# A change to a kernel

A Trainium2 kernel in raw Bass. Each change is traced through the code before it is run; then its result is given, and at the end why.

## The inputs

From the reference program:

~~~python
kernel_name = 'mk_gnn_resnorm_d2_gnn_r16_554ca6'
~~~

The reference program's inputs, by name, type and shape:

~~~text
x: float32 [6250, 256]
src: int32 [100000]
dst: int32 [100000]
edge_type_3: int32 [100000]
node_type_4: int32 [6250]
L0_gnn_W: float32 [256, 256]
L1_gnn_W_Q: float32 [3, 4, 8, 32, 32]
L1_gnn_W_K: float32 [3, 4, 8, 32, 32]
L1_gnn_W_V: float32 [3, 4, 8, 32, 32]
L1_gnn_W_E: float32 [3, 3, 8, 32, 32]
L1_gnn_mu: float32 [3, 8, 3]
L1_gnn_Wo: float32 [3, 256, 256]
L1_gnn_bo: float32 [3, 256]
L1_gnn_ln1_g: float32 [3, 256]
L1_gnn_ln1_b: float32 [3, 256]
L1_gnn_ln2_g: float32 [3, 256]
L1_gnn_ln2_b: float32 [3, 256]
L1_gnn_w1: float32 [3, 256, 1024]
L1_gnn_b1: float32 [3, 1024]
L1_gnn_w2: float32 [3, 1024, 256]
L1_gnn_b2: float32 [3, 256]
L1_gnn_out_g: float32 [256]
L1_gnn_out_b: float32 [256]
~~~

## The kernel

This version passes the check below. Parts that the changes do not touch are left out, as marked.

~~~python
import concourse.bass as bass
from concourse import mybir
from contextlib import ExitStack
F32 = mybir.dt.float32
I32 = mybir.dt.int32
BF16 = mybir.dt.bfloat16
U8 = mybir.dt.uint8
ALU = mybir.AluOpType
ACT = mybir.ActivationFunctionType
AX = mybir.AxisListType
PE_ENGINE = mybir.EngineType.PE
DVE_ENGINE = mybir.EngineType.DVE
ACT_ENGINE = mybir.EngineType.Activation
P = 128
N, E, D = 6250, 100000, 256
LAYERS, HEADS, HD = 3, 8, 32
# ... lines 17 to 22 left out
TILES = 16
DUOS = TILES // 2
NT = 832
BLOCKS = NT // TILES
PAIRS = NT // 2
RING = 16
TURNS = PAIRS // RING
ROUNDS = BLOCKS // 2
assert E // P + WINDOWS <= NT and N <= TYPE_STEP and NPAD < NOWHERE and NT % (2 * TILES) == 0 and TURNS % 2 == 0 and ROUNDS == TURNS
CHUNKS = -(-(NT + 1) // P)
GROUP = 2 * P
BIG = 3.0e38
FLOOR = -1.0e9
EPS = 1e-5
SOFT_EPS = 1e-10
UHEAD = HD + 1
# ... lines 39 to 45 stand in the diff
LOTS = 2 * 55
GCN_WORDS = 2 * LOT
GCN_LOTS = 2 * 54
PROJ = 2 + EDGE_TYPES
REC_PEN, REC_FIRST, REC_LAST, REC_CROSS = 0, 129, 257, 385
CROSS = 2 * TILES + 1
REC_CARRY = REC_CROSS + 2 * CROSS
REC = REC_CARRY + 1
def need(eng, sem, value):
    if isinstance(value, int) and value <= 0:
        return
    eng.wait_ge(sem, value)
def need_apart(eng, sem, value):
    if isinstance(value, int) and value <= 0:
# ... lines 60 to 65 left out
    nc.all_engine_barrier()
IN_RANGE = "windows are clamped to 0..WINDOWS-1 where the words are computed"
def load_words(nc, row, engine, start, tops):
    _, words = nc.values_load_multi_w_load_instructions(
# ... lines 70 to 76 stand in the diff
SEED = 0x5F3759DF
def reciprocal_sqrt(v, value, root, bits, half, done, count):
    at = [count]
    def then(inst):
        at[0] += 1
        inst.then_inc(done, 1)
        v.wait_ge(done, at[0])
    then(v.tensor_single_scalar(bits, value.bitcast(I32), 1, ALU.arith_shift_right))
    then(v.tensor_scalar(root.bitcast(I32), bits, -1.0, float(SEED), ALU.mult, ALU.add))
    for _ in range(3):
        then(v.tensor_tensor(half, value, root, ALU.mult))
        then(v.scalar_tensor_tensor(out=half, in0=half, scalar=-0.5, in1=root, op0=ALU.mult, op1=ALU.mult))
        then(v.scalar_tensor_tensor(out=root, in0=half, scalar=1.5, in1=root, op0=ALU.add, op1=ALU.mult))
class Shared:
    pass
def constants(nc, g):
    with ExitStack() as ctx:
# ... lines 94 to 99 left out
        cleared = ctx.enter_context(nc.semaphore("const_cleared"))
# ... lines 101 to 103 left out
        with nc.Block() as block:
# ... lines 105 to 117 left out
            def _(pool):
# ... lines 119 to 123 left out
                nc.gpsimd.affine_select(out=g.tile_hot[:], in_=g.tile_hot[:], compare_op=ALU.is_ge, fill=0.0,
                                        base=0, pattern=[[-HEADS, TILES]], channel_multiplier=1).then_inc(made, 1)
# ... lines 126 to 132 left out
            def _(v):
# ... lines 134 to 139 left out
                v.tensor_single_scalar(diff[:], diff[:], HEADS - 1, ALU.bitwise_and).then_inc(masks, 1)
                v.wait_ge(masks, 1)
                v.tensor_single_scalar(g.same_head[:], diff[:], 0, ALU.is_equal).then_inc(masks, 1)
# ... lines 143 to 148 left out
                for k in range(NODE_TYPES):
                    v.tensor_scalar(g.type_hot[:, :, k], type_col[:], float(k), None, ALU.is_equal)
        end_phase(nc, [made, masks, cleared, loaded, turned])
def index_tiles(nc, g):
    with ExitStack() as ctx:
        def sb(name, shape, dt=F32):
            return ctx.enter_context(nc.sbuf_tensor(name, shape, dt))
        def sem(name):
            s = ctx.enter_context(nc.semaphore(name))
# ... lines 158 to 163 stand in the diff
        HIST = 2 * TILES
        raw = sb("ix_raw", [P, 3, CHUNKS, P], I32)
        pack = sb("ix_pack", [P, CHUNKS, P])
        low_bits = sb("ix_low_bits", [P, CHUNKS, P], I32)
# ... lines 168 to 172 left out
        first = sb("ix_first", [P, 1])
        probe = sb("ix_probe", [P, 1], I32)
        probed_rows = sb("ix_probed_rows", [P, P], I32)
# ... lines 176 to 187 left out
        wrow = sb("ix_wrow", [P, CHUNKS * P])
        shift_bits = sb("ix_shift_bits", [P, len(SHIFTS), CHUNKS], I32)
        base_row = sb("ix_base_row", [P, CHUNKS], I32)
        listed = sb("ix_listed", [P, CHUNKS, 2 * P])
        unpacked = sb("ix_unpacked", [P, CHUNKS, P], I32)
        type_i = sb("ix_type_i", [P, CHUNKS, P], I32)
# ... lines 194 to 200 left out
        hot = sb("ix_hot", [P, 2, HIST, P], BF16)
        cols = sb("ix_cols", [P, 2, HIST - MORE])
        dist = sb("ix_dist", [P, 2, HIST - MORE, P])
        deg_cols = sb("ix_deg_cols", [P, CHUNKS * P])
# ... lines 205 to 211 stand in the diff
        low_ready, low_counted, probe_ready, probed, end_ready, end_spread = (
            sem("ix_low_ready"), sem("ix_low_counted"), sem("ix_probe_ready"), sem("ix_probed"), sem("ix_end_ready"),
            sem("ix_end_spread"))
# ... lines 215 to 223 left out
            sem("ix_deg_turned"), sem("ix_deg_rows_ready"), sem("ix_deg_ready"), sem("ix_scales_ready"))
        x_in, scaled, scaled_too, key_row_ready, stored = (
            sem("ix_x_in"), sem("ix_scaled"), sem("ix_scaled_too"), sem("ix_key_row_ready"), sem("ix_stored"))
# ... lines 227 to 233 stand in the diff
        rest = E % P
        with nc.Block() as block:
            @block.sync
            def _(sp):
# ... lines 238 to 256 left out
                sp.dma_start(g.x_d[N:N + P, :], g.zeros[:, 0:D]).then_inc(stored, 16)
                sp.dma_start(g.x_d[N + P:NPAD, :], g.zeros[0:NPAD - N - P, 0:D]).then_inc(stored, 16)
# ... lines 259 to 279 left out
            def _(t):
# ... lines 281 to 307 left out
                t.wait_ge(degs_copied, NT // HIST)
# ... lines 309 to 324 left out
            def _(act):
# ... lines 326 to 328 left out
                def hots(r, b):
# ... lines 330 to 336 left out
                    act.activation(hot[:, b, MORE:HIST], dist[:, b], ACT.Relu, bias=1.0, scale=-1.0).then_inc(hot_made_too, 1)
# ... lines 338 to 345 left out
                act.copy(deg_rows[:, 512:lists], ps[:, 5, 0:lists - 512]).then_inc(deg_rows_ready, 1)
# ... lines 347 to 357 left out
            def _(v):
                steps = [0]
                def then(inst):
                    steps[0] += 1
                    inst.then_inc(vec, 1)
                    v.wait_ge(vec, steps[0])
# ... lines 364 to 375 left out
                v.tensor_tensor(low[:], sample_f[:, :, None].to_broadcast(shape), limit_row[:, None, :].to_broadcast(shape),
                                ALU.is_lt).then_inc(low_ready, 1)
# ... lines 378 to 380 left out
                v.scalar_tensor_tensor(out=pack[:], in0=pack[:], scalar=float(P), in1=low_bits[:], op0=ALU.mult, op1=ALU.add).then_inc(packed, 1)
                v.wait_ge(low_counted, 1)
                then(v.tensor_scalar(first[0:WINDOWS], ps[0:WINDOWS, 0, K_COL], -1.0, 0.0, ALU.add, ALU.max))
                v.tensor_copy(probe[:], first[:]).then_inc(probe_ready, 1)
# ... lines 385 to 413 left out
                v.tensor_single_scalar(base_row[:], base[:], 7, ALU.arith_shift_right).then_inc(base_ready, 1)
# ... lines 415 to 434 left out
                for c in range(CHUNKS):
                    v.tensor_tensor(place[:, c, :], low_bits[:, c, :], spare[:, c, :], ALU.add).then_inc(place_ready, 1)
                v.wait_ge(wrow_spread, 1)
                v.tensor_copy(wrow[:], ps[:, 4:6, :].rearrange("p b c -> p (b c)")[:, 0:lists]).then_inc(wrow_copied, 1)
                v.wait_ge(wrow_copied, 1)
                def hots(r, b):
                    need(v, hot_used, r - 1)
                    tiles = g.minus_place[:, bass.ds(HIST * r, MORE)]
                    v.tensor_tensor(hot[:, b, 0:MORE], tiles[:, :, None].to_broadcast([P, MORE, P]),
                                    g.minus_iota[:, None, :].to_broadcast([P, MORE, P]), ALU.is_equal).then_inc(hot_made, 1)
                def degs(r, b):
                    v.wait_ge(hot_used, r + 1)
                    v.tensor_copy(deg_cols[:, bass.ds(HIST * r, HIST)], ps[:, (1, 6)[b], 0:HIST]).then_inc(degs_copied, 1)
# ... lines 448 to 474 left out
                for k in range(0, WINDOWS // CHUNK, 2):
                    rows = x_rows[:, k * CHUNK:(k + 1) * CHUNK, :]
                    v.tensor_tensor(rows, rows, g.dis[:, k * CHUNK:(k + 1) * CHUNK, None].to_broadcast([P, CHUNK, D]),
                                    ALU.mult).then_inc(scaled, 1)
                then(v.tensor_tensor(spare[:], place[:], tv[:, WIN_P, :, None].to_broadcast([P, CHUNKS, P]), ALU.add))
                then(v.scalar_tensor_tensor(out=key_row[:], in0=spare[:], scalar=1.0, in1=valid[:], op0=ALU.add, op1=ALU.mult))
# ... lines 481 to 498 stand in the diff
                    count = min(lots - skip - (turn > 0), (NT + LOT) // LOT)
                    whole_row = row[part:part + 1, 0:NT + LOT].rearrange("p (b u) -> p b u", u=LOT)
                    v.tensor_scalar(words[:, skip:skip + count, word + turn:word + LOT], whole_row[:, 0:count, 0:LOT - turn],
                                    float(factor), float(offset), ALU.mult, ALU.add)
# ... lines 503 to 520 stand in the diff
        r = 2 * i + half
        first = isinstance(r, int) and r == 0
        nc.gpsimd.tensor_copy(stage[:, half, :], idx[:, bass.ds(2 * RING * r, 2 * RING)]).then_inc(staged, 1)
        need_apart(pool, staged, r + 1)
        for k in range(RING):
            if not first:
                for sem in used:
                    need_apart(pool, sem, RING * (r - 1) + k + 1)
            for j in range(2):
                fetch(k, j, stage[:, half, 2 * k + j:2 * k + j + 1])
# ... lines 531 to 535 left out
GCN_EVAC = 3
def gcn_edges(nc, g):
    with ExitStack() as ctx:
        def sb(name, shape, dt=F32):
            return ctx.enter_context(nc.sbuf_tensor(name, shape, dt))
        def sem(name):
            s = ctx.enter_context(nc.semaphore(name))
            sems.append(s)
            return s
        sems = []
        rows = sb("gc_rows", [P, RING * 2 * D])
        stage = sb("gc_stage", [P, 2, 2 * RING], I32)
# ... lines 548 to 551 left out
        staged, placed, hot_ready, summed, evacuated, cleared = (
# ... lines 553 to 563 left out
        ends_ready, crossed, vec, rec_ready, stored = (
# ... lines 565 to 567 left out
        flat = g.ps[:].rearrange("p b c -> p (b c)")
        with nc.Block() as block:
            @block.sync
            def _(sp):
                def load_keys(i):
                    for b in range(2):
                        tiles = g.key_d[bass.ds(2 * TILES * i + TILES * b, TILES), :]
                        sp.dma_start(kt[:, b, :], tiles[:, None, :].to_broadcast([TILES, HEADS, P])).then_inc(keys_in[b], 16)
                def store_hots(i, b):
                    blk = 2 * i + b
# ... lines 578 to 607 left out
            def _(act):
                def evacuate(n, j, words, w):
# ... lines 610 to 614 left out
                    act.copy(dest, source).then_inc(evacuated, 1)
# ... lines 616 to 637 left out
            def _(t):
                def clear(bank):
                    return t.matmul(bank, g.zeros_b[:, 0:P], g.zeros_b[:, 0:D], start=True, stop=True, skip_group_check=True)
                def turn(i):
                    for k in range(RING):
# ... lines 643 to 656 left out
                        for j in range(2):
                            mm = t.matmul(at[j], hot[:, k, j, :], rows[:, (2 * k + j) * D:(2 * k + j + 1) * D],
                                          start=False, stop=True, skip_group_check=True)
                            if j == 1:
                                mm.then_inc(summed, 1)
                            need(t, evacuated, 2 * n + j)
                            clear(after[j])
                        if k == AT_CROSS:
                            t.wait_ge(ends_ready, i + 1)
                            t.matmul(g.ps[:, CROSS_BANK, 0:2 * CROSS], g.same_head[:], ends[:].rearrange("p q c -> p (q c)"),
                                     start=True, stop=True).then_inc(crossed, 1)
# ... lines 668 to 674 left out
            def _(v):
# ... lines 676 to 679 left out
                def tile_ends(i):
                    for b in range(2):
                        v.wait_ge(keys_in[b], 16 * i + 16)
                    own = g.tile_hot[:, None, :].to_broadcast([P, 2, TILES])
# ... lines 684 to 689 left out
                    v.tensor_copy(last_key[:], kt[:, 1, P - 1:P]).then_inc(ends_ready, 1)
                def record(i):
                    signals = [SIGNALS * i + 2]
                    def then(inst):
                        signals[0] = signals[0] + 1
                        inst.then_inc(vec, 1)
                        v.wait_ge(vec, signals[0])
                    before = g.before[:, bass.ds(2 * i, 2)]
# ... lines 698 to 703 left out
                    v.wait_ge(crossed, i + 1)
# ... lines 705 to 717 left out
                def make_hot(i, k):
# ... lines 719 to 726 left out
                    v.tensor_tensor(hot[:, k], place[:, 2 * k:2 * k + 2, None].to_broadcast([P, 2, P]),
                                    g.minus_iota[:, None, :].to_broadcast([P, 2, P]), ALU.is_equal).then_inc(hot_ready, 1)
# ... lines 729 to 794 left out
def gcn_nodes(nc, g):
    with ExitStack() as ctx:
        def sb(name, shape, dt=F32):
            return ctx.enter_context(nc.sbuf_tensor(name, shape, dt))
        def sem(name):
            s = ctx.enter_context(nc.semaphore(name))
            sems.append(s)
            return s
# ... lines 803 to 817 left out
        with nc.Block() as block:
# ... lines 819 to 827 left out
            def _(pool):
                def emit(n, b, i):
                    if real(n):
                        sums = g.sums[:, bass.ds(2 * UROW * n + UROW, 2 * UROW)].rearrange("p (w c) -> p w c", w=2)
# ... lines 832 to 879 left out
def project(nc, g, layer):
    with ExitStack() as ctx:
        def sb(name, shape, dt=F32):
            return ctx.enter_context(nc.sbuf_tensor(name, shape, dt))
        def sem(name):
            s = ctx.enter_context(nc.semaphore(name))
            sems.append(s)
            return s
# ... lines 888 to 914 left out
        with nc.Block() as block:
            @block.sync
            def _(sp):
# ... lines 918 to 921 left out
                sp.dma_start(mu[:].rearrange("p h t -> p (h t)"),
                             g.mu[bass.ds(layer, 1)].rearrange("a h t -> a (h t)")
                             .to_broadcast([P, HEADS * EDGE_TYPES])).then_inc(k_in, 16)
                def store(i):
                    for b in range(2):
# ... lines 927 to 930 left out
                        sp.dma_start(rows[:, :, D:SLOT],
                                     vs[:, b].rearrange("p h e -> p (h e)")[:, None, :]
                                     .to_broadcast([P, EDGE_TYPES, UROW])).then_inc(stored[b], 16)
# ... lines 934 to 1018 left out
            def _(pool):
                nc.gpsimd.memset(vs[:, :, :, HD:UHEAD], 1.0).then_inc(ones_set, 1)
# ... lines 1021 to 1035 left out
            def _(v):
                v.wait_ge(k_in, 16 * (NODE_TYPES + 2))
                v.tensor_scalar(mu[:], mu[:], float(HD) ** -0.5, None, ALU.mult).then_inc(mu_scaled, 1)
# ... lines 1039 to 1050 left out
                for half in range(2):
                    shape = [P, 4, EDGE_TYPES, HD]
                    d = v.tensor_tensor(w[:, 4 * half:4 * half + 4, 2:PROJ, :],
                                        ps[:, 2 + half, 0:4 * EDGE_TYPES * HD].rearrange("p (h t e) -> p h t e", h=4, t=EDGE_TYPES),
                                        mu[:, 4 * half:4 * half + 4, :, None].to_broadcast(shape), ALU.mult)
# ... lines 1056 to 1063 left out
LAG_SCORE = 3
LAG_WEIGH = 14
LAG_SUM = 15
LAG_EVAC = 31
# ... lines 1068 to 1074 stand in the diff
        def sb(name, shape):
            return ctx.enter_context(nc.sbuf_tensor(name, shape, F32))
        self.wo = sb("nw_wo", [P, 2, D])
        self.w1 = sb("nw_w1", [P, 2, HIDDEN])
# ... lines 1079 to 1082 left out
def attention_edges(nc, g, layer, nw):
    with ExitStack() as ctx:
        def sb(name, shape, dt=F32):
            return ctx.enter_context(nc.sbuf_tensor(name, shape, dt))
        def sem(name):
            s = ctx.enter_context(nc.semaphore(name))
            sems.append(s)
            return s
        sems = []
        kv = sb("at_kv", [P, 2 * RING, SLOT])
        stage = sb("at_stage", [P, 2, 2 * RING], I32)
        prod = sb("at_prod", [P, 2, GROUP * 2])
        wv = sb("at_wv", [P, WRING, 2, UROW])
        hot = sb("at_hot", [P, HRING, 2, P])
        hot_t = sb("at_hot_t", [P, HRING, 2, P])
        hot8 = sb("at_hot8", [P, 2, DUOS, GROUP], U8)
        hot_t8 = sb("at_hot_t8", [P, 2, DUOS, GROUP], U8)
        rec = sb("at_rec", [P, 2, REC])
        score = sb("at_score", [P, 2, TILES, HEADS])
        weight = sb("at_weight", [P, 2, TILES, HEADS])
# ... lines 1103 to 1107 left out
        ends_max = sb("at_ends_max", [P, 2, 2])
        fall = sb("at_fall", [P, 1])
        fall_row = sb("at_fall_row", [P, P])
# ... lines 1111 to 1116 stand in the diff
        staged = sem("at_staged")
# ... lines 1118 to 1127 stand in the diff
        landed_before = 32 * TURNS * (layer + 1)
        def soft(at, width):
            return ps[:, SOFT_BANK, at:at + width]
        SCORES_AT, ENDS_AT, FADE_AT = 0, P, 176
        def steps(i, emit):
            for k in range(RING):
                def at(lag, k=k):
                    n = RING * i + (k - lag)
                    if isinstance(n, int) and not 0 <= n < PAIRS:
# ... lines 1137 to 1149 stand in the diff
            with eng.Fori(2, TURNS) as i:
                turn(i)
            turn(TURNS)
        def block_words(part, engine, i, k, tops):
            return load_words(nc, g.tab[part:part + 1], engine, 4 * WORDS * i + (k // LOT_DUOS) * WORDS, tops)
        with nc.Block() as block:
            @block.sync
            def _(sp):
                def load_columns(i, b):
                    blk = 2 * i + b
                    need_apart(sp, t_cast, DUOS * (blk - 1))
                    sp.dma_start(hot_t8[:, b].rearrange("p u e -> p (u e)"),
                                 g.hot_t_d[bass.ds(blk, 1)].rearrange("b p c -> (b p) c")).then_inc(hot_t_in[b], 16)
                def load_rows(i, b):
                    blk = 2 * i + b
                    need_apart(sp, h_cast, DUOS * (blk - 1))
                    sp.dma_start(hot8[:, b].rearrange("p u e -> p (u e)"),
                                 g.hot_d[bass.ds(blk, 1)].rearrange("b p c -> (b p) c")).then_inc(hot_in[b], 16)
                def load_record(i, b):
                    blk = 2 * i + b
                    need_apart(sp, tops_ready, blk - 1)
                    sp.dma_start(rec[:, b, :], g.rec_d[bass.ds(blk, 1)].rearrange("b p r -> (b p) r")).then_inc(rec_in[b], 16)
# ... lines 1172 to 1181 left out
                for k, dram in enumerate((g.bo, g.ln1_g, g.ln1_b, g.b2, g.ln2_g, g.ln2_b)):
                    sp.dma_start(nw.rows[:, k, :], dram[bass.ds(layer, 1), :].to_broadcast([P, D])).then_inc(nw.loaded, 16)
# ... lines 1184 to 1192 left out
            def _(pool):
# ... lines 1194 to 1197 left out
                gather_tiles(nc, pool, g.idx_kv, stage, staged, (weighed, weighed_too), fetch)
            @block.scalar
            def _(act):
                def evacuate(t, words, w, first_of_block=None):
                    source, dest = flat[:, bass.ds(words[w], UROW)], g.sums[:, bass.ds(words[LOT + w], UROW)]
# ... lines 1203 to 1209 stand in the diff
                def emit(k, at, i, words):
                    if k % LOT_DUOS == 0:
                        words[:] = block_words(64, ACT_ENGINE, i, k, EVAC_TOPS)
                    u, w = k % DUOS, 2 * (k % LOT_DUOS)
                    if now := at(LAG_EVAC // 2 + 1):
                        n, slot, turn = now
                        evacuate(2 * n + 1, words, w)
                    if now := at(LAG_WEIGH):
                        n, slot, turn = now
                        par, place = divmod(slot, DUOS)
                        if place == 0:
                            act.wait_ge(hot_in[par], 16 * turn + 16)
                        need(act, summed, 2 * (n - HRING + 1))
                        act.copy(hot[:, slot % HRING].rearrange("p j e -> p (j e)"), hot8[:, par, place, :]).then_inc(h_cast, 1)
                    if now := at(LAG_EVAC // 2):
                        n, slot, turn = now
                        evacuate(2 * n, words, w + 1, 2 * turn + slot // DUOS if slot % DUOS == 0 else None)
                    if now := at(0):
                        n, slot, turn = now
                        b = slot // DUOS
                        if u == 0:
                            act.wait_ge(hot_t_in[b], 16 * turn + 16)
                        need(act, q_ready, n - HRING + 1)
                        act.copy(hot_t[:, slot % HRING].rearrange("p j e -> p (j e)"), hot_t8[:, b, u, :]).then_inc(t_cast, 1)
# ... lines 1234 to 1240 stand in the diff
                                       ACT.Exp).then_inc(weights_ready, 1)
                    if now := at(LAG_WEIGH):
                        n, slot, turn = now
                        par, place = divmod(slot, DUOS)
                        if place == 0:
                            act.wait_ge(weights_ready, 2 * turn + par + 1)
                        need(act, summed, 2 * (n - WRING + 1))
                        for j in range(2):
                            d = act.activation(wv[:, slot % WRING, j, SPLIT * UHEAD:UROW], kv[:, 2 * slot + j, D + SPLIT * UHEAD:SLOT], ACT.Copy,
                                               scale=weight[:, par, 2 * place + j, SPLIT:HEADS])
# ... lines 1251 to 1256 left out
                evacuate(NT, words, LOT - 1)
            @block.tensor
            def _(t):
                def clear(bank):
                    return t.matmul(bank, g.zeros_b[:, 0:P], g.zeros_b[:], start=True, stop=True, skip_group_check=True)
                def emit(k, at, i, words):
# ... lines 1263 to 1265 left out
                    if now := at(LAG_SUM):
                        n, slot, turn = now
                        own = [flat[:, bass.ds(words[LOT + w + j], UROW)] for j in range(2)]
                        following = [flat[:, bass.ds(words[2 * LOT + w + j], UROW)] for j in range(2)]
                        for ap in own + following:
                            t.lower_ap(ap)
# ... lines 1272 to 1279 stand in the diff
                            need(t, evacuated, 2 * n + j)
                            clear(following[j])
                    if now := at(LAG_Q):
                        n, slot, turn = now
                        q_rows = [g.sums[:, bass.ds(words[w + j], D)] for j in range(2)]
                        for ap in q_rows:
                            t.lower_ap(ap)
                        t.wait_ge(t_cast, n + 1)
                        need(t, multiplied, n - QRING + 1)
                        for j in range(2):
                            mm = t.matmul(ps[:, slot % QRING, j * D:(j + 1) * D], hot_t[:, slot % HRING, j, :], q_rows[j],
                                          start=True, stop=True)
                        mm.then_inc(q_ready, 1)
                    if blk := soft_block(i, k, SOFT_TURN):
                        b, par = blk
                        t.wait_ge(scored, DUOS * (b + 1))
                        need(t, weights_ready, b)
                        t.transpose(soft(SCORES_AT, P), score[:, par].rearrange("p t h -> p (t h)"),
                                    g.ident[:]).then_inc(scores_turned, 1)
                    if blk := soft_block(i, k, SOFT_CROSS):
                        b, par = blk
                        t.wait_ge(ends_ready, b + 1)
                        t.matmul(soft(ENDS_AT, CROSS), g.same_head[:], ends[:], start=True, stop=True).then_inc(crossed, 1)
                    if blk := soft_block(i, k, SOFT_OUT):
                        b, par = blk
                        t.wait_ge(tops_ready, b + 1)
                        t.matmul(soft(FADE_AT, HEADS), fall_row[:], g.ident[:, 0:HEADS], start=True, stop=True)
                        t.matmul(soft(SCORES_AT, P), g.ident[:], score[:, par].rearrange("p t h -> p (t h)"),
                                 start=True, stop=False)
                        t.matmul(soft(SCORES_AT, P), top_all[:], g.minus_ident[:],
                                 start=False, stop=True).then_inc(lowered, 1)
# ... lines 1311 to 1313 left out
                for bank in range(SUM_BANKS):
                    d = clear(ps[:, SUM_BANK + bank, 0:UROW])
                d.then_inc(cleared, 1)
# ... lines 1317 to 1325 stand in the diff
                        v.wait_ge(g.landed[slot], landed_before + 32 * turn + 32)
                        keys = kv[:, 2 * slot:2 * slot + 2, 0:D]
                        v.tensor_tensor(prod[:, slot % 2].rearrange("p (j c) -> p j c", j=2),
                                        ps[:, slot % QRING, :].rearrange("p (j c) -> p j c", j=2), keys,
                                        ALU.mult).then_inc(multiplied, 1)
                    if across:
                        b, par = across
                        v.wait_ge(crossed, b + 1)
                        need(v, lowered, b)
                        shape = [P, 2, CROSS]
                        v.tensor_tensor(seen[:], soft(ENDS_AT, CROSS)[:, None, :].to_broadcast(shape),
                                        rec[:, par, REC_CROSS:REC_CARRY].rearrange("p (k c) -> p k c", k=2),
                                        ALU.add).then_inc(softened, 1)
                    if weigh_now:
                        n, slot, turn = weigh_now
                        par, w = divmod(slot, DUOS)
                        if w == 0:
                            v.wait_ge(weights_ready, 2 * turn + par + 1)
# ... lines 1344 to 1348 left out
                    if maxima:
                        b, par = maxima
                        v.wait_ge(scores_turned, b + 1)
                        v.wait_ge(rec_in[par], 8 * (b - par) + 16)
                        need(v, crossed, b)
                        v.tensor_tensor(ends[:, CROSS - 1:CROSS], g.tile_hot[:, TILES - 1:TILES],
                                        ends_max[:, 1 - par, 1:2], ALU.mult)
                        v.tensor_scalar(floor[:], soft(SCORES_AT, P), FLOOR, None, ALU.max).then_inc(softened, 1)
                    if across:
                        b, par = across
                        v.wait_ge(softened, 7 * b + 5)
                        v.tensor_reduce(ends_max[:, par, :], seen[:], AX.X, ALU.max).then_inc(softened, 1)
                    if score_now:
                        n, slot, turn = score_now
                        par, w = divmod(slot, DUOS)
                        v.wait_ge(multiplied, n + 1)
                        if w == 0:
                            need(v, lowered, 2 * turn + par - 1)
# ... lines 1367 to 1382 stand in the diff
                        v.tensor_tensor_scan(run[:], rec[:, par, REC_PEN:REC_PEN + P], floor[:], 0.0, ALU.add,
                                             ALU.max).then_inc(softened, 1)
                    if across:
                        b, par = across
                        v.wait_ge(softened, 7 * b + 6)
                        v.tensor_tensor(fall[:], soft(ENDS_AT + CROSS - 1, 1), ends_max[:, par, 0:1],
                                        ALU.subtract).then_inc(softened, 1)
                        v.scalar_tensor_tensor(out=top_first[:], in0=rec[:, par, REC_FIRST:REC_FIRST + P],
                                               scalar=ends_max[:, par, 0:1], in1=top[:], op0=ALU.add,
                                               op1=ALU.max).then_inc(softened, 1)
                    if maxima:
                        b, par = maxima
                        v.wait_ge(softened, 7 * b + 3)
                        v.tensor_tensor_scan(top[:, ::-1], rec[:, par, REC_PEN + P:REC_PEN:-1], run[:, ::-1], 0.0,
                                             ALU.add, ALU.max).then_inc(softened, 1)
                        v.wait_ge(softened, 7 * b + 4)
                        shape = [P, 2, TILES]
                        v.tensor_tensor(ends[:, 0:2 * TILES].rearrange("p (k t) -> p k t", k=2),
                                        g.tile_hot[:, None, :].to_broadcast(shape),
                                        top[:, ::P - 1][:, :, None].to_broadcast(shape), ALU.mult).then_inc(ends_ready, 1)
                    if across:
                        b, par = across
                        v.wait_ge(softened, 7 * b + 7)
                        v.tensor_scalar(fall_row[:], g.iota[:], rec[:, par, REC_CARRY:REC_CARRY + 1], fall[:],
                                        ALU.is_equal, ALU.mult)
                        v.wait_ge(softened, 7 * b + 8)
                        v.scalar_tensor_tensor(out=top_all[:], in0=rec[:, par, REC_LAST:REC_LAST + P],
                                               scalar=ends_max[:, par, 1:2], in1=top_first[:], op0=ALU.add,
                                               op1=ALU.max).then_inc(tops_ready, 1)
                def turn(i):
                    steps(i, lambda k, at: emit(k, at, i))
# ... lines 1414 to 1419 stand in the diff
        def sb(name, shape, dt=F32):
            return ctx.enter_context(nc.sbuf_tensor(name, shape, dt))
        def sem(name):
            s = ctx.enter_context(nc.semaphore(name))
            sems.append(s)
            return s
# ... lines 1426 to 1430 left out
        some = sb("an_some", [P, 2, 2, HEADS])
        part = sb("an_part", [P, 2, 2, HEADS])
# ... lines 1433 to 1458 left out
        with nc.Block() as block:
# ... lines 1460 to 1558 left out
            def _(v):
                v.wait_ge(w_in, 16 * 10)
                def average(n, b):
                    sums = g.sums[:, bass.ds(2 * UROW * n + UROW, 2 * UROW)].rearrange("p (w h e) -> p w h e", w=2, h=HEADS)
                    need(v, a_turned, n - 1)
                    v.tensor_scalar(some[:, b], sums[:, :, :, HD], SOFT_EPS, None, ALU.add).then_inc(shared, 1)
# ... lines 1565 to 1567 left out
                    v.tensor_tensor(a[:, b].rearrange("p w (h e) -> p w h e", h=HEADS),
                                    sums[:, :, :, 0:HD],
                                    part[:, b, :, :, None].to_broadcast([P, 2, HEADS, HD]), ALU.mult).then_inc(averaged, 1)
# ... lines 1571 to 1594 left out
def last_norms(nc, g):
    with ExitStack() as ctx:
        def sb(name, shape, dt=F32):
            return ctx.enter_context(nc.sbuf_tensor(name, shape, dt))
        def sem(name):
            s = ctx.enter_context(nc.semaphore(name))
            sems.append(s)
            return s
# ... lines 1603 to 1619 left out
        w_in, vec, normed, gained, shifted, summed, final = (
# ... lines 1621 to 1630 left out
        with nc.Block() as block:
            @block.sync
            def _(sp):
                sp.dma_start(rows[:, 0, :], g.out_g.rearrange("(a d) -> a d", a=1).to_broadcast([P, D])).then_inc(w_in, 16)
                sp.dma_start(rows[:, 1, :], g.out_b.rearrange("(a d) -> a d", a=1).to_broadcast([P, D])).then_inc(w_in, 16)
# ... lines 1636 to 1643 left out
            def _(v):
# ... lines 1645 to 1648 left out
                def emit(n, b, i):
# ... lines 1650 to 1655 left out
                    if real(n - LAG):
                        v.wait_ge(summed, n - LAG + 1)
# ... lines 1658 to 1701 left out
            def _(pool):
                pool.wait_ge(w_in, 32)
                def emit(n, b, i):
                    if real(n):
# ... lines 1706 to 1713 left out
                        nc.gpsimd.tensor_tensor(z[:, b], yg[:], x1b[:], ALU.add).then_inc(summed, 1)
# ... lines 1715 to 1719 left out
def gnn_kernel(nc, ins, out):
# ... lines 1721 to 1735 left out
    g.rec_d = dram("block_records", (BLOCKS, P, REC))
    with ExitStack() as ctx:
        def sb(name, shape, dt=F32):
            return ctx.enter_context(nc.sbuf_tensor(name, shape, dt))
        g.ps = ctx.enter_context(nc.psum_tensor("ps", [P, 8, 512], F32))
# ... lines 1741 to 1744 left out
        g.zeros = sb("zeros", [P, D])
        g.same_head = sb("same_head", [P, P])
        g.tile_hot = sb("tile_hot", [P, TILES])
        g.type_hot = sb("type_hot", [P, WINDOWS, NODE_TYPES])
        g.dis = sb("dis", [P, WINDOWS])
# ... lines 1750 to 1756 stand in the diff
                nc.sbuf_tensor("minus_iota", [P, P], F32) as g.minus_iota, \
                nc.sbuf_tensor("minus_place", [P, CHUNKS * P], F32) as g.minus_place, \
                nc.sbuf_tensor("gcn_words", [P, GCN_LOTS * GCN_WORDS], I32) as g.gcn_tab, \
                nc.sbuf_tensor("idx_x", [P, NT], I32) as g.idx_x:
# ... lines 1761 to 1785 left out
~~~

## The check

Each version is built for the chip and then run in the instruction-level simulator with its race detector on. The run must end, and the outputs must be finite and agree with the reference within bounds. A version can fail by a data race, a semaphore race, a deadlock, NaN or inf, wrong values, a read of memory that it has not written, or a refusal by the build. The simulator fills memory that was never written with NaN and refuses most reads of bytes that still belong to an earlier tile.

## Change 1, to the kernel above

~~~diff
--- before.py
+++ after.py
@@ -39,7 +39,9 @@
 UROW = HEADS * UHEAD
 SLOT = D + UROW
 ROWS = WINDOWS + 2
+FIRST_ROW, ZERO_ROW = ROWS, ROWS + 2
 SUM_BANK, SUM_BANKS = 5, 3
+MARKS = CHUNKS * P // TILES
 LOT = 8
 LOT_DUOS = LOT // 2
 WORDS = 3 * LOT
@@ -70,7 +72,7 @@
         row[0:1, bass.ds(start, len(tops))], [engine], skip_runtime_bounds_check_because=IN_RANGE)
     return [nc.s_assert_within(w, 0, top, skip_runtime_bounds_check_because=IN_RANGE) for w, top in zip(words, tops)]
 SUM_TOP = (SUM_BANK + SUM_BANKS - 1) * 512
-ROW_TOP = (ROWS - 1) * UROW
+ROW_TOP = ZERO_ROW * UROW
 EVAC_TOPS = [SUM_TOP] * LOT + [ROW_TOP] * LOT
 PE_TOPS = [ROW_TOP] * LOT + [SUM_TOP] * 2 * LOT
 RSQRT_SIGNALS = 11
@@ -158,6 +160,7 @@
             sems.append(s)
             return s
         sems = []
+        lists = CHUNKS * P
         CHUNK = 5
         MORE = 21
         SHIFTS = (64, 32, 16, 8, 4, 2, 1)
@@ -205,7 +208,11 @@
         deg_rows = sb("ix_deg_rows", [P, CHUNKS * P])
         bank_row = sb("ix_bank_row", [P, 3, CHUNKS * P])
         row_int = sb("ix_row_int", [P, CHUNKS * P], I32)
-        row_tmp = sb("ix_row_tmp", [P, CHUNKS * P])
+        stretch, past = (listed[:].rearrange("p c e -> p (c e)")[:, k * lists:(k + 1) * lists] for k in range(2))
+        free = dist[:].rearrange("p b u e -> p (b u e)")
+        where = free[:, 0:2 * lists].rearrange("p (k t) -> p k t", k=2)
+        marks = free[:, 2 * lists:2 * lists + 9 * MARKS].rearrange("p (m b) -> p m b", m=9)
+        row_tmp = deg_cols
         cleared, iotas, loaded, loaded_rest, packed, tabled, rowed = (
             sem("ix_cleared"), sem("ix_iotas"), sem("ix_loaded"), sem("ix_loaded_rest"), sem("ix_packed"),
             sem("ix_tabled"), sem("ix_rowed"))
@@ -227,7 +234,6 @@
         ps = g.ps
         K_COL, END_AT, DEG_AT = slice(0, 1), slice(64, 64 + WINDOWS), slice(128, 128 + WINDOWS)
         x_rows = g.sums[:, 0:WINDOWS * D].rearrange("p (w c) -> p w c", c=D)
-        lists = CHUNKS * P
         whole = N // P
         full = E // P // P
         tail = E // P - full * P
@@ -481,18 +487,19 @@
                 v.tensor_scalar(key_row[:], key_row[:], -1.0, None, ALU.add).then_inc(key_row_ready, 1)
                 v.memset(g.before[:, 0:1], 1.0)
                 v.tensor_scalar(g.before[:, 1:BLOCKS], wrow[:, TILES - 1:NT - 1:TILES], -float(P), 1.0, ALU.mult, ALU.add)
-                then(v.tensor_scalar(row_int[:], wrow[:], 43.0, None, ALU.mult))
-                then(v.tensor_single_scalar(row_int[:], row_int[:], 7, ALU.arith_shift_right))
                 OWN, NEXT, LAST = range(3)
-                then(v.scalar_tensor_tensor(out=bank_row[:, OWN], in0=row_int[:], scalar=-float(SUM_BANKS), in1=wrow[:],
-                                            op0=ALU.mult, op1=ALU.add))
-                then(v.tensor_scalar(row_tmp[:], bank_row[:, OWN], float(SUM_BANKS - 1), None, ALU.is_lt))
-                then(v.scalar_tensor_tensor(out=bank_row[:, NEXT], in0=bank_row[:, OWN], scalar=1.0, in1=row_tmp[:],
-                                            op0=ALU.add, op1=ALU.mult))
-                then(v.tensor_scalar(row_tmp[:], bank_row[:, OWN], 0.0, None, ALU.is_equal))
-                then(v.scalar_tensor_tensor(out=bank_row[:, LAST], in0=row_tmp[:], scalar=float(SUM_BANKS), in1=bank_row[:, OWN],
-                                            op0=ALU.mult, op1=ALU.add))
-                then(v.tensor_scalar(bank_row[:, LAST], bank_row[:, LAST], -1.0, None, ALU.add))
+                def banks(of):
+                    then(v.tensor_scalar(row_int[:], of, 43.0, None, ALU.mult))
+                    then(v.tensor_single_scalar(row_int[:], row_int[:], 7, ALU.arith_shift_right))
+                    then(v.scalar_tensor_tensor(out=bank_row[:, OWN], in0=row_int[:], scalar=-float(SUM_BANKS), in1=of,
+                                                op0=ALU.mult, op1=ALU.add))
+                    then(v.tensor_scalar(row_tmp[:], bank_row[:, OWN], float(SUM_BANKS - 1), None, ALU.is_lt))
+                    then(v.scalar_tensor_tensor(out=bank_row[:, NEXT], in0=bank_row[:, OWN], scalar=1.0, in1=row_tmp[:],
+                                                op0=ALU.add, op1=ALU.mult))
+                    then(v.tensor_scalar(row_tmp[:], bank_row[:, OWN], 0.0, None, ALU.is_equal))
+                    then(v.scalar_tensor_tensor(out=bank_row[:, LAST], in0=row_tmp[:], scalar=float(SUM_BANKS),
+                                                in1=bank_row[:, OWN], op0=ALU.mult, op1=ALU.add))
+                    then(v.tensor_scalar(bank_row[:, LAST], bank_row[:, LAST], -1.0, None, ALU.add))
                 def table(tab, lots, words_each, part, word, lag, row, factor, offset):
                     words = tab[part:part + 1, 0:lots * words_each].rearrange("p (b c) -> p b c", c=words_each)
                     skip, turn = divmod(lag, LOT)
@@ -503,18 +510,60 @@
                     if turn:
                         v.tensor_scalar(words[:, skip + 1:skip + 1 + count, word:word + turn],
                                         whole_row[:, 0:count, LOT - turn:LOT], float(factor), float(offset), ALU.mult, ALU.add)
+                START_W, END_W, GOES_ON, MORE_THAN, WAS_FIRST, FIRST_OF, FIRST_BEFORE, TO_FIRST, TO_NEXT = range(9)
+                by_block = wrow[:].rearrange("p (b u) -> p b u", u=TILES)
+                v.memset(marks[:, END_W, 0:1], -1.0)
+                v.memset(marks[:, FIRST_OF, 0:MARKS:2], float(FIRST_ROW))
+                v.memset(marks[:, FIRST_OF, 1:MARKS:2], float(FIRST_ROW + 1))
+                v.memset(marks[:, FIRST_BEFORE, 0:MARKS:2], float(FIRST_ROW + 1))
+                v.memset(marks[:, FIRST_BEFORE, 1:MARKS:2], float(FIRST_ROW))
+                v.memset(marks[:, WAS_FIRST, 0:1], 0.0)
+                v.memset(g.sums[:, ZERO_ROW * UROW:(ZERO_ROW + 1) * UROW], 0.0)
+                v.tensor_copy(marks[:, START_W], by_block[:, :, 0])
+                then(v.tensor_copy(marks[:, END_W, 1:MARKS], by_block[:, 0:MARKS - 1, TILES - 1]))
+                v.tensor_tensor(marks[:, WAS_FIRST, 1:MARKS], marks[:, END_W, 1:MARKS], marks[:, START_W, 0:MARKS - 1], ALU.is_equal)
+                then(v.tensor_tensor(marks[:, GOES_ON], marks[:, START_W], marks[:, END_W], ALU.is_equal))
+                then(v.tensor_tensor_scan(marks[:, MORE_THAN], marks[:, GOES_ON], g.zeros[:, 0:MARKS], 0.0, ALU.add, ALU.add))
+                then(v.tensor_tensor(marks[:, TO_NEXT], marks[:, FIRST_BEFORE], marks[:, END_W], ALU.subtract))
+                then(v.scalar_tensor_tensor(out=marks[:, TO_FIRST], in0=marks[:, TO_NEXT], scalar=-1.0, in1=marks[:, WAS_FIRST],
+                                            op0=ALU.add, op1=ALU.mult))
+                then(v.scalar_tensor_tensor(out=marks[:, TO_FIRST], in0=marks[:, END_W], scalar=1.0, in1=marks[:, TO_FIRST],
+                                            op0=ALU.add, op1=ALU.add))
+                then(v.tensor_tensor(marks[:, TO_FIRST], marks[:, TO_FIRST], marks[:, START_W], ALU.subtract))
+                then(v.tensor_tensor(marks[:, TO_NEXT], marks[:, FIRST_OF], marks[:, START_W], ALU.subtract))
+                then(v.tensor_scalar(marks[:, TO_NEXT], marks[:, TO_NEXT], -1.0, None, ALU.add))
+                def spread(mark):
+                    return marks[:, mark, :, None].to_broadcast([P, MARKS, TILES])
+                def blocks_of(row):
+                    return row.rearrange("p (b u) -> p b u", u=TILES)
+                v.tensor_tensor(blocks_of(stretch), by_block, spread(MORE_THAN), ALU.add)
+                then(v.tensor_tensor(blocks_of(past), by_block, spread(START_W), ALU.subtract))
+                v.scalar_tensor_tensor(out=blocks_of(where[:, 0]), in0=blocks_of(past), scalar=0.0, in1=spread(TO_FIRST),
+                                       op0=ALU.is_equal, op1=ALU.mult)
+                then(v.scalar_tensor_tensor(out=blocks_of(where[:, 1]), in0=blocks_of(past), scalar=1.0, in1=spread(TO_NEXT),
+                                            op0=ALU.is_equal, op1=ALU.mult))
+                then(v.tensor_tensor(where[:, 0], where[:, 0], where[:, 1], ALU.add))
+                then(v.tensor_tensor(where[:, 0], where[:, 0], wrow[:], ALU.add))
+                then(v.tensor_scalar(marks[:, START_W], marks[:, START_W], 1.0, None, ALU.add))
+                then(v.scalar_tensor_tensor(out=marks[:, END_W], in0=marks[:, START_W], scalar=-float(ZERO_ROW),
+                                            in1=marks[:, GOES_ON], op0=ALU.add, op1=ALU.mult))
+                pairs = g.tab[0:1, 0:2 * BLOCKS].rearrange("p (b c) -> p b c", c=2)
+                v.tensor_scalar(pairs[:, :, 0], marks[0:1, START_W, 0:BLOCKS], float(UROW), None, ALU.mult)
+                v.tensor_scalar(pairs[:, :, 1], marks[0:1, END_W, 0:BLOCKS], float(ZERO_ROW), float(UROW), ALU.add, ALU.mult)
                 first_bank = SUM_BANK * 512
                 own, following, previous = bank_row[:, OWN], bank_row[:, NEXT], bank_row[:, LAST]
+                banks(wrow[:])
+                table(g.gcn_tab, GCN_LOTS, GCN_WORDS, 32, 0, 0, own, 512, first_bank)
+                table(g.gcn_tab, GCN_LOTS, GCN_WORDS, 32, LOT, 0, following, 512, first_bank)
+                table(g.gcn_tab, GCN_LOTS, GCN_WORDS, 64, 0, GCN_EVAC, previous, 512, first_bank)
+                table(g.gcn_tab, GCN_LOTS, GCN_WORDS, 64, LOT, GCN_EVAC, wrow, UROW, 0)
+                then(v.memset(row_tmp[:], 0.0))
+                banks(stretch)
                 table(g.tab, LOTS, WORDS, 32, 0, 2 * LAG_Q, wrow, UROW, 2 * UROW)
                 table(g.tab, LOTS, WORDS, 32, LOT, 2 * LAG_SUM, own, 512, first_bank)
                 table(g.tab, LOTS, WORDS, 32, 2 * LOT, 2 * LAG_SUM, following, 512, first_bank)
                 table(g.tab, LOTS, WORDS, 64, 0, LAG_EVAC, previous, 512, first_bank)
-                table(g.tab, LOTS, WORDS, 64, LOT, LAG_EVAC, wrow, UROW, 0)
-                v.tensor_scalar(g.tab[0:1, 1:BLOCKS], own[0:1, TILES - 1:NT - 1:TILES], 512.0, float(first_bank), ALU.mult, ALU.add)
-                table(g.gcn_tab, GCN_LOTS, GCN_WORDS, 32, 0, 0, own, 512, first_bank)
-                table(g.gcn_tab, GCN_LOTS, GCN_WORDS, 32, LOT, 0, following, 512, first_bank)
-                table(g.gcn_tab, GCN_LOTS, GCN_WORDS, 64, 0, GCN_EVAC, previous, 512, first_bank)
-                table(g.gcn_tab, GCN_LOTS, GCN_WORDS, 64, LOT, GCN_EVAC, wrow, UROW, 0)
+                table(g.tab, LOTS, WORDS, 64, LOT, LAG_EVAC, where[:, 0], UROW, 0)
         end_phase(nc, sems)
 def gather_tiles(nc, pool, idx, stage, staged, used, fetch):
     def turn(i, half):
@@ -1068,7 +1117,8 @@
 SPLIT = 7
 HRING = 4
 WRING = 4
-SOFT_TURN, SOFT_CROSS, SOFT_OUT, SOFT_WEIGHTS, SOFT_RESCALE = 3, 4, 5, 6, 7
+SOFT_TURN, SOFT_CROSS, SOFT_OUT, SOFT_WEIGHTS = 3, 4, 5, 6
+MERGE = 0
 HC = HIDDEN // P
 class NodeWeights:
     def __init__(self, nc, ctx):
@@ -1111,6 +1161,7 @@
         top_first = sb("at_top_first", [P, P])
         top_all = sb("at_top_all", [P, P])
         fade = sb("at_fade", [P, 2, HEADS])
+        faded_sums = sb("at_faded_sums", [P, UROW])
         rec_in = [sem(f"at_rec_in{b}") for b in range(2)]
         hot_in = [sem(f"at_hot_in{b}") for b in range(2)]
         hot_t_in = [sem(f"at_hot_t_in{b}") for b in range(2)]
@@ -1118,10 +1169,10 @@
         (t_cast, h_cast, q_ready, multiplied, scored, weighed, weighed_too, summed, evacuated, cleared) = (
             sem("at_t_cast"), sem("at_h_cast"), sem("at_q_ready"), sem("at_multiplied"), sem("at_scored"),
             sem("at_weighed"), sem("at_weighed_too"), sem("at_summed"), sem("at_evacuated"), sem("at_cleared"))
-        (scores_turned, softened, ends_ready, crossed, tops_ready, lowered, faded, weights_ready, rescaled) = (
+        (scores_turned, softened, ends_ready, crossed, tops_ready, lowered, faded, weights_ready, merging, merged) = (
             sem("at_scores_turned"), sem("at_softened"), sem("at_ends_ready"), sem("at_crossed"),
             sem("at_tops_ready"), sem("at_lowered"), sem("at_faded"),
-            sem("at_weights_ready"), sem("at_rescaled"))
+            sem("at_weights_ready"), sem("at_merging"), sem("at_merged"))
         ps = g.ps
         flat = ps[:].rearrange("p b c -> p (b c)")
         QRING, SOFT_BANK = 4, 4
@@ -1137,13 +1188,13 @@
                         return None
                     return n, (k - lag) % RING, i + (k - lag) // RING
                 emit(k, at)
-        def soft_block(i, k, stage):
+        def soft_block(i, k, stage, back=1):
             if k % DUOS != stage:
                 return None
-            b = 2 * i + k // DUOS - 1
+            b = 2 * i + k // DUOS - back
             if isinstance(b, int) and not 0 <= b < BLOCKS:
                 return None
-            return b, (k // DUOS - 1) % 2
+            return b, (k // DUOS - back) % 2
         def all_turns(eng, turn):
             turn(0)
             turn(1)
@@ -1203,7 +1254,7 @@
                     act.lower_ap(source)
                     act.lower_ap(dest)
                     if first_of_block is not None:
-                        need(act, rescaled, first_of_block)
+                        need(act, merged, first_of_block - 1)
                     need(act, summed, t)
                     need_apart(act, evacuated, t)
                     act.copy(dest, source).then_inc(evacuated, 1)
@@ -1234,7 +1285,7 @@
                     if blk := soft_block(i, k, SOFT_WEIGHTS):
                         b, par = blk
                         act.wait_ge(lowered, b + 1)
-                        need(act, rescaled, b - 2)
+                        need(act, merged, b - 1)
                         act.activation(fade[:, par, :], soft(FADE_AT, HEADS), ACT.Exp).then_inc(faded, 1)
                         need(act, weighed, DUOS * (b - 1))
                         act.activation(weight[:, par], soft(SCORES_AT, P).rearrange("p (t h) -> p t h", h=HEADS),
@@ -1272,8 +1323,6 @@
                         t.wait_ge(weighed, n + 1)
                         t.wait_ge(weighed_too, n + 1)
                         t.wait_ge(h_cast, n + 1)
-                        if slot % DUOS == 0:
-                            need(t, rescaled, 2 * turn + slot // DUOS)
                         for j in range(2):
                             t.matmul(own[j], hot[:, slot % HRING, j, :], wv[:, slot % WRING, j, :],
                                      start=False, stop=True, skip_group_check=True).then_inc(summed, 1)
@@ -1317,9 +1366,29 @@
                 all_turns(t, turn)
             @block.vector
             def _(v):
+                def fade_sums(b, par):
+                    to, before = load_words(nc, g.tab[0:1], DVE_ENGINE, 2 * b, [ROW_TOP, ROW_TOP])
+                    to, before = g.sums[:, bass.ds(to, UROW)], g.sums[:, bass.ds(before, UROW)]
+                    v.lower_ap(to)
+                    v.lower_ap(before)
+                    v.wait_ge(faded, b + 1)
+                    need(v, merged, b)
+                    v.wait_ge(evacuated, TILES * (b + 1) + 1)
+                    v.tensor_tensor(faded_sums[:].rearrange("p (h e) -> p h e", h=HEADS),
+                                    before.rearrange("p (h e) -> p h e", h=HEADS),
+                                    fade[:, par, :, None].to_broadcast([P, HEADS, UHEAD]), ALU.mult).then_inc(merging, 1)
+                    return to
+                def add_first(b, par, to):
+                    first = (FIRST_ROW + par) * UROW
+                    v.wait_ge(merging, b + 1)
+                    v.tensor_tensor(to, faded_sums[:], g.sums[:, first:first + UROW], ALU.add).then_inc(merged, 1)
                 def emit(k, at, i):
                     score_now, weigh_now = at(LAG_SCORE), at(LAG_WEIGH)
                     maxima, across = soft_block(i, k, SOFT_TURN), soft_block(i, k, SOFT_CROSS)
+                    merge = soft_block(i, k, MERGE, 3)
+                    if merge:
+                        b, par = merge
+                        to = fade_sums(b, par)
                     if score_now:
                         n, slot, turn = score_now
                         v.wait_ge(q_ready, n + 1)
@@ -1367,16 +1436,9 @@
                         v.tensor_reduce(score[:, par, 2 * w:2 * w + 2, :],
                                         prod[:, slot % 2].rearrange("p (j h e) -> p j h e", j=2, h=HEADS),
                                         AX.X, ALU.add).then_inc(scored, 1)
-                    if blk := soft_block(i, k, SOFT_RESCALE):
-                        b, par = blk
-                        if not (isinstance(b, int) and b == 0):
-                            word, = load_words(nc, g.tab[0:1], DVE_ENGINE, b, [SUM_TOP])
-                            state = flat[:, bass.ds(word, UROW)].rearrange("p (h e) -> p h e", h=HEADS)
-                            v.lower_ap(state)
-                            v.wait_ge(faded, b + 1)
-                            v.wait_ge(summed, TILES * b)
-                            v.tensor_tensor(state, state, fade[:, par, :, None].to_broadcast([P, HEADS, UHEAD]),
-                                            ALU.mult).then_inc(rescaled, 1)
+                    if merge:
+                        b, par = merge
+                        add_first(b, par, to)
                     if maxima:
                         b, par = maxima
                         v.wait_ge(softened, 7 * b + 2)
@@ -1414,6 +1476,7 @@
                 v.memset(ends_max[:], 0.0).then_inc(softened, 1)
                 v.wait_ge(softened, 1)
                 all_turns(v, turn)
+                add_first(BLOCKS - 1, (BLOCKS - 1) % 2, fade_sums(BLOCKS - 1, (BLOCKS - 1) % 2))
         end_phase(nc, sems)
 def attention_nodes(nc, g, layer, nw):
     with ExitStack() as ctx:
@@ -1750,7 +1813,7 @@
         g.zeros_b = sb("zeros_b", [P, UROW], BF16)
         g.tab = sb("words", [P, LOTS * WORDS], I32)
         g.idx_kv = sb("idx_kv", [P, NT], I32)
-        g.sums = sb("sums", [P, ROWS * UROW])
+        g.sums = sb("sums", [P, (ROWS + 3) * UROW])
         g.landed = [ctx.enter_context(nc.semaphore(f"landed{k}")) for k in range(RING)]
         constants(nc, g)
         with nc.sbuf_tensor("before", [P, BLOCKS], F32) as g.before, \
~~~

### Trace

1. Hunks in order.
- Constants: `FIRST_ROW` = ROWS, `ZERO_ROW` = ROWS+2, `MARKS`.
- `ROW_TOP` is raised.
- `lists` moves up. `stretch`, `past`, `where`, `marks` and `row_tmp` become views of `listed`, `dist` and `deg_cols`.
- `banks(of)` wraps the bank arithmetic. `marks` arithmetic is added, with word pairs in `g.tab[0:1]`. The attention bank tables follow `stretch`, and evacuation rows follow `where[:, 0]`.
- `SOFT_RESCALE` goes and `MERGE` = 0 comes.
- `faded_sums` is added. `rescaled` becomes `merging` and `merged`. `soft_block` gains `back`.
- ACT waits on `merged`; the PE wait on `rescaled` goes.
- DVE gains `fade_sums` and `add_first`, loses the PSUM rescale, and gets one final merge after the turns.
- `g.sums` grows by three rows.

2. Sizes. `NT` = 832 and `TILES` = 16 give BLOCKS = 52, CHUNKS = 7, lists = 896, MARKS = 56. UROW = 8·33 = 264. `WINDOWS` is in left-out lines; `x_d[N + P:NPAD]` and `WINDOWS // CHUNK` fit 50 windows, so ROWS = 52. `listed` has 7·256 = 1792 = 2·896 words. `dist` has 2·11·128 = 2816 against 1792 + 504 = 2296. `deg_cols` has 896. All views fit. `g.sums` has rows 0..54 and ZERO_ROW is 54, inside. Attention grows by 3168 + 1056 bytes; the full total cannot be formed, since global buffers are left out.

3. Are the reused bytes free? `dist` is last read by ACT for `hot`, which PE uses, and `degs` waits `hot_used`. `deg_cols` feeds the degree rows, from which `g.dis` comes, read before this code. The last reads of `listed` are in left-out lines, so nothing is concluded there.

4. Is `stretch` right? GOES_ON[0] compares 0 with -1, giving 0. The scan adds one at each block that continues its window, so every block starts a new stretch. The 43/128 division is exact below 128; 50 plus at most 55 gives 105. Banks remain s mod 3.

5. WAR in the second `banks(stretch)`: it rewrites `bank_row` after the gcn tables read it. `then(v.memset(row_tmp[:], 0.0))` waits for a DVE instruction issued after those tables, on a strict FIFO engine. That closes it.

6. Where does evacuation t go? For block B with past = 0, TO_FIRST + wrow is `FIRST_BEFORE` if WAS_FIRST, otherwise END_W+1. With past = 1, TO_NEXT + wrow is `FIRST_OF`. With past ≥ 2 it is wrow. Block 0 gives row 0, a dummy. For t = 832, WAS_FIRST[52] = 1 gives FIRST_ROW+1, the parity of block 51. The values are right.

7. Merge words: to = (START+1)·264; before = the same row when GOES_ON, otherwise ZERO_ROW, which is memset. DVE reads only SBUF here, which is legal.

8. Merge counts. `back=3` gives b = 2i + k//8 − 3. Turn 0 does none; turn 1 at k = 8 does b = 0; turn 2 does 1 and 2; turn 26 does 49 and 50; the final call does 51. `merged` reaches 52. Parity (k//8−3)%2 agrees with b.

9. Deadlock? With p the pair step, `fade_sums(b)` stands at p = 8b+24. Its `evacuated` ≥ 16(b+1)+1 comes from evacuate(16(b+1)) at p = 8b+8+15 = 8b+23 on ACT. That needs `merged` ≥ b, made by `add_first(b-1)` at p = 8b+16. `faded` b+1 is issued at p = 8b+14 and needs `merged` ≥ b−1, made at p = 8b+8. At the end, evacuate(832) makes `evacuated` 833 = 16·52+1. No cycle is seen.

10. PE without `rescaled`: tile t clears bank s+1 after evacuations 0..t−1. Stretch s−2, which owned that bank, was evacuated during stretch s−1. The DVE no longer touches these banks, so the removed wait leaves nothing open.

11. Is `FIRST_ROW + par` quiet when `add_first(b)` reads it? The read follows only `v.wait_ge(evacuated, TILES * (b + 1) + 1)`, meaning evacuate(16(b+1)) is finished. But every tile evacuates: `act.copy(dest, source)` runs for each t and rewrites the same row while `where` stays unchanged. If block b lies wholly in one window, WAS_FIRST[b+1] = 1, and every tile of block b+1 with past = 0 writes FIRST_ROW+par(b). When block b+1 holds several past = 0 tiles, evacuate(16(b+1)+1) and later ones write the row too.

12. Is that held off by another wait? The `merged` wait is under `if first_of_block is not None`, passed only with slot % 8 == 0 and even t. At 16(b+1) it needs only `merged` ≥ b, i.e. `add_first(b-1)`. Evacuate(16(b+1)+1) stands at ACT step n+16 = 8b+24 with `first_of_block` None. It waits `summed` ≥ 16(b+1)+1, which needs `weighed` for pair 8b+8, issued by DVE at step 8b+22, before `add_first(b)`. Evacuate(16(b+1)+2) also needs only that pair. So neither is ordered after the read, and the read does not wait for them.

13. Does the data reach it? Under a roughly even draw windows hold about 2048 edges, hence 16 or 17 tiles. Block 0 is then all window 0, so WAS_FIRST[1] = 1. If window 0 has 16 tiles, block 1 is all window 1, past = 0 throughout, and evacuations 17..31 write FIRST_ROW while `add_first(0)` reads it. If it has 17, only t = 16 is past = 0, and block 0 escapes.

14. Later blocks: on such a draw windows drift about half a tile per block, about 24 over the run, so the offset crosses 16. There a 17-tile window starts in the last tile of block b−1 and fills block b. Block b+1 begins with a fresh window of at least 16 tiles, so it is past = 0 throughout with WAS_FIRST = 1. The same overlap arises there whatever window 0 did. The rewritten values are the same sums, so the numbers may agree, yet the accesses are an unordered ACT write and DVE read of the same SBUF bytes.

15. Other new rows. `to` is row START+1. In block b+1 evacuations with past = 0 use FIRST when WAS_FIRST and otherwise END+1, a later window; with past = 1 they use `FIRST_OF` and with past ≥ 2 wrow, above START+1, so they avoid it. The q row at the same place, window START−1, was read before `summed` reached this block. `faded_sums` is guarded by `merged` ≥ b, and `fade[par]` by `merged` ≥ b−1.

16. Weighing: arithmetic, counts and liveness hold. The open fault is the read of the first-row buffer against repeated evacuations in the next block, unordered by any printed wait and reached near the offset crossing on almost any even draw. Space and `listed` stay unseen risks. The forecast is a data race.

Verdict before the run: it fails with a data race (chance of passing: 27 in 100).

### Result

The version failed with a data race.

~~~text
RaceCondition: Single-core race (core 0)
READ(sums) without proper synchronization with prior op WRITE(sums) which is Activation instruction #2036, but this READ is only synchronized with Activation instructions through #2026.
Prior Instruction I-7175 : ACT TensorCopy out=[dt.float32@sums_set:R[Activation_tmp_7170][[14520, 128], [1, 264]]] in=[dt.float32@ps_set:R[Activation_tmp_7166][[4096, 128], [1, 264]]]  update:S[at_evacuated]++1
Current Instruction I-11833 : DVE TensorTensor wait:S[at_merging]>=1 out=[dt.float32@sums_set:R[DVE_tmp_11816][[14520, 128], [1, 264]]] in=[dt.float32@at_faded_sums_set:[[264, 128], [1, 264]], dt.float32@sums_set+13728:[[14520, 128], [1, 264]]] op=AluOpType.add  update:S[at_merged]++1
~~~

## Trying a fix

Step 11, with 12 and 13, found it. `sums_set+13728` is 52·264, row `FIRST_ROW`; `at_merging` ≥ 1 marks DVE's `add_first(0)`. ACT's copy #2036 is a repeated evacuation of block 1, while the read is ordered only through #2026.

~~~diff
--- before.py
+++ after.py
@@ -1119,5 +1119,5 @@
 WRING = 4
 SOFT_TURN, SOFT_CROSS, SOFT_OUT, SOFT_WEIGHTS = 3, 4, 5, 6
-MERGE = 0
+MERGE, ADD_FIRST = 0, 7
 HC = HIDDEN // P
 class NodeWeights:
@@ -1286,5 +1286,5 @@
                         b, par = blk
                         act.wait_ge(lowered, b + 1)
-                        need(act, merged, b - 1)
+                        need(act, merging, b - 1)
                         act.activation(fade[:, par, :], soft(FADE_AT, HEADS), ACT.Exp).then_inc(faded, 1)
                         need(act, weighed, DUOS * (b - 1))
@@ -1368,7 +1368,6 @@
             def _(v):
                 def fade_sums(b, par):
-                    to, before = load_words(nc, g.tab[0:1], DVE_ENGINE, 2 * b, [ROW_TOP, ROW_TOP])
-                    to, before = g.sums[:, bass.ds(to, UROW)], g.sums[:, bass.ds(before, UROW)]
-                    v.lower_ap(to)
+                    before, = load_words(nc, g.tab[0:1], DVE_ENGINE, 2 * b + 1, [ROW_TOP])
+                    before = g.sums[:, bass.ds(before, UROW)]
                     v.lower_ap(before)
                     v.wait_ge(faded, b + 1)
@@ -1378,6 +1377,8 @@
                                     before.rearrange("p (h e) -> p h e", h=HEADS),
                                     fade[:, par, :, None].to_broadcast([P, HEADS, UHEAD]), ALU.mult).then_inc(merging, 1)
-                    return to
-                def add_first(b, par, to):
+                def add_first(b, par):
+                    to, = load_words(nc, g.tab[0:1], DVE_ENGINE, 2 * b, [ROW_TOP])
+                    to = g.sums[:, bass.ds(to, UROW)]
+                    v.lower_ap(to)
                     first = (FIRST_ROW + par) * UROW
                     v.wait_ge(merging, b + 1)
@@ -1389,5 +1390,9 @@
                     if merge:
                         b, par = merge
-                        to = fade_sums(b, par)
+                        fade_sums(b, par)
+                    if add := soft_block(i, k, ADD_FIRST, 3):
+                        b, par = add
+                        v.wait_ge(evacuated, TILES * (b + 2))
+                        add_first(b, par)
                     if score_now:
                         n, slot, turn = score_now
@@ -1437,7 +1442,4 @@
                                         prod[:, slot % 2].rearrange("p (j h e) -> p j h e", j=2, h=HEADS),
                                         AX.X, ALU.add).then_inc(scored, 1)
-                    if merge:
-                        b, par = merge
-                        add_first(b, par, to)
                     if maxima:
                         b, par = maxima
@@ -1477,5 +1479,6 @@
                 v.wait_ge(softened, 1)
                 all_turns(v, turn)
-                add_first(BLOCKS - 1, (BLOCKS - 1) % 2, fade_sums(BLOCKS - 1, (BLOCKS - 1) % 2))
+                fade_sums(BLOCKS - 1, (BLOCKS - 1) % 2)
+                add_first(BLOCKS - 1, (BLOCKS - 1) % 2)
         end_phase(nc, sems)
 def attention_nodes(nc, g, layer, nw):
~~~

`add_first(b)` now follows every evacuation of block b+1, and the existing `merged` wait holds block b+2 back. It runs at step 8b+31, where ACT makes evacuation 16b+31 before waiting on `merged`. Waiting on `merging` frees `fade` at 8b+24 and avoids a cycle at 8b+30. The last block waits for 833. Risks are the unprinted `LAG_Q` and left-out waits, DVE registers, and a race on another row; a pass is more likely than not. Chance of passing: 77 in 100.

The patched version passed the check.

The run confirms that the added `v.wait_ge(evacuated, TILES * (b + 2))` and the moved `add_first` pass together; no hunk was tested alone, and the patched version was not run on a chip. The patch cures the fault by real order and keeps the merge in SBUF. `add_first(b)` comes seven pair steps later, at step 8b+31, the step at which ACT makes evacuation 16b+31. That #2036 belongs to block 1 is inferred from the code.

## Why change 1 failed

The message's rule decides the case: a read must be synchronized with every prior write that overlaps it, not just with the one that first supplied the value. Before the change, DVE read no evacuated row inside the edge phase. The end of the phase stood between the repeated copies and the first reader, so repeats needed no order of their own against that reader.

On a chip (not run), each repeat copies bank s−1 while PE sums into s and clears s+1, so it stores identical bytes. By the code the sums should survive, so the objection is likely the checker's only. The skill page on the architecture still calls unsynced concurrent access a hazard.

The trace in hindsight. The forecast before the first run was right, and steps 11 and 12 decided it. The message settles WINDOWS + 2 = 52 and, by 14520 = 55·264, the 55 rows, which step 2 inferred around a left-out line. It also shows block 0, so the escape in step 13, window 0 with 17 tiles, likely did not occur and step 14's drift was not needed. Steps 13 and 14 rested on guessed tile counts. Step 3's doubt about `listed` stays with left-out code; the patched version keeps those views and passes.

One detail of step 13 is false: evacuations 23 to 31 are not among the unordered writes. Evacuation 23 waits for `summed` ≥ 23, which takes in tile 22 of pair 11. DVE weighs that pair at step 25, after it has issued `add_first(0)` at step 24, and its queue is a strict FIFO. Only evacuations 17 to 22 can meet the read. A second wait holds evacuation 31. By step 9's count `faded` for b = 2 stands at pair step 30 and needs `merged` ≥ 1, and evacuation 31 stands at step 31 on the same engine, so it follows `add_first(0)`. Step 12 did not weigh that second wait, though its two evacuations come before it and its conclusion holds. The second wait shaped the repair: with `add_first` at step 8b+31, it would have closed a cycle had it stayed on `merged`.

To carry over. When a buffer formerly read only after a phase gains a reader inside it, list every write to it, repeats of the same value included, and check that the reader's wait covers the last one or that the next is held until the read is done.
